# A change to a kernel

A Trainium2 kernel in raw Bass. Each change is traced through the code before it is run; then its result is given, and at the end why.

## The inputs

From the reference program:

~~~python
kernel_name = 'mk_recurrent_d1_jaxref_r2_1e5ea2'
~~~

The reference program's inputs, by name, type and shape:

~~~text
L0_attn_x: float32 [16, 1024, 512]
L0_attn_W_el: float32 [512, 24]
L0_attn_b_el: float32 [24]
L0_attn_W_le: float32 [24, 512]
L0_attn_b_le: float32 [512]
L0_ffn_router_w: float32 [8, 512]
L0_ffn_expert_weights: float32 [8, 512, 512]
~~~

## The kernel

This version passes the check below. Parts that the changes do not touch are left out, as marked.

~~~python
import math
from contextlib import ExitStack
import numpy as np
import concourse.bass as bass
from concourse import mybir
F32 = mybir.dt.float32
F16 = mybir.dt.float16
I32 = mybir.dt.int32
BF16 = mybir.dt.bfloat16
ALU = mybir.AluOpType
ACT = mybir.ActivationFunctionType
AXX = mybir.AxisListType.X
RMAX = bass.bass_isa.ReduceOp.max
P = 128
HALVES = 2
GOLAY_N, GOLAY_R = 24, 12
XS = 1024.0
CS = 16384.0
WS = 8192.0
EPS = 1e-5
INFO_W = 64
GT = 4
U = 4
FAR = 1 << 20
BLOCKS = (2, 4, 8, 16, 32)
def fourier_constants(E):
    H = E // 2
# ... lines 28 to 38 left out
    C = E // P
# ... lines 40 to 46 left out
def routing_constants(NE, cap, TB):
    pairs = [(a, b) for a in range(NE) for b in range(a + 1, NE)]
    first, second = np.asarray(pairs).T
    q = np.arange(len(pairs))
    ramp = NE - np.arange(NE)
    key = NE * (NE - first) + (NE - second)
    region = q * cap
    carry = np.tile(np.arange(TB) > 0, len(pairs))
    tile = np.arange(P)[:, None] + P * np.arange(2)[None, :]
    not_before = -(np.arange(P)[:, None] >= np.arange(P)[None, :]).astype(np.float64)
    same = np.concatenate([ramp, key, first, second, region, region // P, carry])
    return np.concatenate([np.broadcast_to(same, (P, same.size)), tile, not_before], axis=1)
def build(nc, x_in, W_el, b_el, W_le, b_le, router_w, experts, consts, out):
    B, S, E = x_in.shape
    NE = experts.shape[0]
    N = B * S
    T = N // P
    C = E // P
    H = E // 2
    CH = H // P
    NG = T // GT
    TB = U * GT
    R = T // TB
    NL = NE + GOLAY_N
    LH = 4
    NQ = NE * (NE - 1) // 2
    NT = -(-(T + NQ - 1) // U) * U
    TROWS = NQ * T + 2 * P
# ... lines 75 to 77 left out
    info_dram = nc.dram_tensor("token_info", (N, INFO_W), F32, kind="Internal").ap()
    info_tiles = info_dram.rearrange("(t p) w -> p t w", p=P)
    pair_tokens = nc.dram_tensor("pair_tokens", (TROWS, P), I32, kind="Internal").ap()
    pair_slots = pair_tokens.rearrange("r (c o) -> (r c) o", o=1)
    ctx = ExitStack()
    with ctx:
        def sb(name, shape, dt=F32):
            return ctx.enter_context(nc.sbuf_tensor(name, shape, dt))
        def sem(name):
            return ctx.enter_context(nc.semaphore(name))
# ... lines 88 to 92 left out
        CW = NE + 5 * NQ + NQ * TB + 2 + P
# ... lines 94 to 136 left out
        tile_tok = sb("tile_tok", [P, 2 * P], I32)
        tile_exp = sb("tile_exp", [1, 2, 2 * P], I32)
        gidx = sb("gidx", [P, U], I32)
        sidx = sb("sidx", [P, U], I32)
        small = sb("small", [P, 256])
        psum = ctx.enter_context(nc.psum_tensor("banks", [P, 8, 512], F32))
# ... lines 143 to 178 left out
        def two(t, i):
            return t[:, i:i + 2 * E].rearrange("p (s e) -> p s e", s=2)
        def two16(t, i):
            return t[:, i:i + E].bitcast(F16).rearrange("p (s e) -> p s e", s=2)
        x2 = xb[:, 0:U * E].rearrange("p (s e) -> p s e", s=U)
        raw2, uv2, o2, ysb2, s2, sg2 = (two(xb, U * E + 2 * E * i) for i in range(6))
        t2, z2, g2 = (two(arena, 2 * E * i) for i in range(3))
        hi2, lo2 = (two16(arena, 6 * E + E * i) for i in range(2))
        hl2 = arena[:, 8 * E:10 * E].bitcast(F16).rearrange("p (s v c e) -> p s v c e", s=2, v=2, c=C)
        bT2 = arena[0:96, 10 * E:10 * E + P].bitcast(BF16).rearrange("p (s e) -> p s e", s=2)
        inf2 = arena[:, 11 * E:11 * E + U * INFO_W].rearrange("p (s w) -> p s w", s=U)
        v, at = {}, 0
        for name, m in (("st", 12), ("mv", 4), ("ve", 2), ("sd", 2), ("r0", 2), ("rt", 2), ("mu", 5), ("cnt", 5), ("ly", 5),
                        ("D", 1), ("wD", 1), ("a", 1), ("b", 1), ("arg", C), ("ph", C), ("s1", C), ("q1", C), ("q2", C)):
            v[name] = small[:, at:at + m]
            at += m
        v["st"] = v["st"].rearrange("p (r k) -> p r k", r=2)
        v["mv"] = v["mv"].rearrange("p (r k) -> p r k", r=2)
        def sems(names):
            return [sem(x) for x in names.split()]
        ld_x01, ld_cst, ld_small, ld_router = sems("ld_x01 ld_cst ld_small ld_router")
        ld_w = [sem(f"ld_w{i}") for i in range(LH)]
        ld_x = [sem(f"ld_x{i}") for i in range(U)]
        dch, pch, d_ready, act_setup, filt_ready = sems("vector_chain pool_chain d_ready act_setup filt_ready")
        ident_ready, ones_ready, info_init, zeroed, far_ready, far_stored = sems(
            "ident_ready ones_ready info_init zeroed far_ready far_stored")
        c_mm, c_copied, c_lo_ready, m_mm, wel_ready, m_copied, rt_mm, wcat_raw, wmean_mm, wcat_ready, wle_ready = sems(
            "c_mm c_copied c_lo_ready m_mm wel_ready m_copied rt_mm wcat_raw wmean_mm wcat_ready wle_ready")
        amax_ready, amax_red, wscale_ready, wpm_ready, whi_ready, wlo_ready = sems(
            "amax_ready amax_red wscale_ready wpm_ready whi_ready wlo_ready")
        sort_init, iota_ready = sems("sort_init iota_ready")
        t1_done, t1_copied, mm1_done, latT_copied, back_done, lat_copied = sems(
            "t1_done t1_copied mm1_done latT_copied back_done lat_copied")
        stats_ready, aggr_ready, var_ready, sd_ready, newton, rstd_ready = sems(
            "stats_ready aggr_ready var_ready sd_ready newton rstd_ready")
        route_a, route_c, route_d, dx_ready, exp_ready, corr_ready, bits_copied = sems(
            "route_a route_c route_d dx_ready exp_ready corr_ready bits_copied")
        pairs_ready, rank_mm, slot_ready, scattered, info_ready, info_stored = sems(
            "pairs_ready rank_mm slot_ready scattered info_ready info_stored")
        slot_seen, latT_seen = sems("slot_seen latT_seen")
        rows_ready, rows_loaded, rows_float, rows_turned, exps_mm, tiles_ready = sems(
            "rows_ready rows_loaded rows_float rows_turned exps_mm tiles_ready")
        ld_x2 = [sem(f"ld_x2_{i}") for i in range(U)]
        stored = [sem(f"stored{i}") for i in range(2)]
        inf_init, gidx_ready, sidx_ready, raw_ready, uv_ready, hi_ready, split_ready = sems(
            "inf_init gidx_ready sidx_ready raw_ready uv_ready hi_ready split_ready")
        uvT_done, hl_ready, e_done, t_ready, z_ready, g_ready, y_done, y_copied, s_ready, sg_ready, o_ready = sems(
            "uvT_done hl_ready e_done t_ready z_ready g_ready y_done y_copied s_ready sg_ready o_ready")
        block = ctx.enter_context(nc.Block())
        def after(eng, s, v):
            if isinstance(v, int) and v <= 0:
                return
            eng.wait_ge(s, v)
        def rounds(eng, count, step, head=1):
            for i in range(head):
                for k in range(U):
                    step(i, k)
            with eng.Fori(head, count - 1) as i:
                for k in range(U):
                    step(i, k)
            for k in range(U):
                step(count - 1, k, last=True)
        def at(i, k, ahead):
            return i + (k + ahead) // U, (k + ahead) % U
        def later_than_first(i):
            return not (isinstance(i, int) and i == 0)
        @block.sync
        def _(sp):
# ... lines 247 to 263 left out
            def load(i, k):
                after(sp, t1_done, GT * ((i - 1) * U + k + 1))
                after(sp, stats_ready, (i - 1) * U + k + 1)
                sp.dma_start(xbuf[:, k], x_tiles[:, bass.ds((i * U + k) * GT, GT), :]).then_inc(ld_x[k], 16)
            for k in range(U):
                load(0, k)
# ... lines 270 to 273 left out
        def _(pool):
            G = nc.gpsimd
            n = [0]
            def link(ins):
                n[0] += 1
                ins.then_inc(pch, 1)
                pool.wait_ge(pch, n[0])
            G.memset(wle, 0.0).then_inc(zeroed, 1)
# ... lines 282 to 293 left out
            G.memset(info_bits[:, :, :, GOLAY_N:GOLAY_N + 1], 1.0).then_inc(info_init, 1)
            for half in range(NE // LH):
                pool.wait_ge(amax_ready, LH * (half + 1))
                hs = slice(LH * half, LH * half + LH)
                G.partition_all_reduce(amax_all[:, hs], amax[:, hs], P, RMAX).then_inc(amax_red, 1)
                for e in range(LH * half, LH * half + LH):
                    after(pool, whi_ready, e - 1)
                    after(pool, wlo_ready, e - 1)
                    r, w = raw[:, e % LH], wpm[:, e % 2]
                    G.tensor_tensor(w[:, 0:CH], r[:, 0:CH], r[:, CH:C], ALU.add)
                    G.tensor_tensor(w[:, CH:C], r[:, 0:CH], r[:, CH:C], ALU.subtract).then_inc(wpm_ready, 1)
            def scatter(i):
                pool.wait_ge(slot_ready, i + 1)
                pool.sem_inc(slot_seen, 1)
                for t in range(TB):
                    pool.indirect_dma_start(
                        out=pair_slots, out_offset=bass.IndirectOffsetOnAxis(ap=slot[:, 0, t:t + 1], axis=0),
                        in_=tok[:, 1, t:t + 1], in_offset=None).then_inc(scattered, 16)
            pool.wait_ge(far_stored, 16)
            scatter(0)
# ... lines 314 to 316 left out
            pool.wait_ge(scattered, 16 * T)
            pool.wait_ge(rows_ready, 1)
            for h in range(2):
                pool.indirect_dma_start(out=tokT[:, h], out_offset=None, in_=pair_tokens,
                                        in_offset=bass.IndirectOffsetOnAxis(ap=trow[:, h:h + 1], axis=0)).then_inc(rows_loaded, 16)
            G.memset(arena[:, 11 * E:11 * E + U * INFO_W], 0.0).then_inc(inf_init, 1)
            pool.wait_ge(inf_init, 1)
            pool.wait_ge(info_stored, 16 * R)
            def gather(k):
                tokens = bass.IndirectOffsetOnAxis(ap=gidx[:, k:k + 1], axis=0)
                pool.indirect_dma_start(out=x2[:, k], out_offset=None, in_=x_rows, in_offset=tokens,
                                        bounds_check=N - 1, oob_is_err=False).then_inc(ld_x2[k], 16)
                pool.indirect_dma_start(out=inf2[:, k], out_offset=None, in_=info_dram, in_offset=tokens,
                                        bounds_check=N - 1, oob_is_err=False).then_inc(ld_x2[k], 16)
            def scatter_out(k):
                pool.indirect_dma_start(out=out_rows, out_offset=bass.IndirectOffsetOnAxis(ap=sidx[:, k:k + 1], axis=0),
                                        in_=o2[:, k % 2], in_offset=None,
                                        bounds_check=N - 1, oob_is_err=False).then_inc(stored[k % 2], 16)
            def halves(i, k):
                j, b = i * U + k, k % 2
                pool.wait_ge(ld_x2[k], 32 * (i + 1))
                after(pool, uv_ready, j - 1)
                G.tensor_tensor(raw2[:, b, 0:H], x2[:, k, 0:H], x2[:, k, H:E], ALU.add)
                G.tensor_tensor(raw2[:, b, H:E], x2[:, k, 0:H], x2[:, k, H:E], ALU.subtract).then_inc(raw_ready, 1)
            def step(i, k, last=False):
                j, b = i * U + k, k % 2
                first = not later_than_first(i) and k == 0
                if not first:
                    pool.wait_ge(o_ready, j)
                    pool.wait_ge(sidx_ready, j)
                if not (last and k + 3 >= U):
                    pool.wait_ge(gidx_ready, j + 4)
                if not (last and k + 2 >= U):
                    halves(*at(i, k, 2))
                if not first:
                    scatter_out((k - 1) % U)
                if not (last and k + 3 >= U):
                    gather((k + 3) % U)
                pool.wait_ge(y_copied, j + 1)
                after(pool, sg_ready, j - 1)
                G.tensor_tensor(s2[:, b, 0:H], ysb2[:, b, 0:H], ysb2[:, b, H:E], ALU.add)
                G.tensor_tensor(s2[:, b, H:E], ysb2[:, b, 0:H], ysb2[:, b, H:E], ALU.subtract).then_inc(s_ready, 1)
                pool.wait_ge(sg_ready, j + 1)
                after(pool, stored[b], 16 * (i * (U // 2) + k // 2))
                G.tensor_tensor(o2[:, b], sg2[:, b], x2[:, k], ALU.add).then_inc(o_ready, 1)
            for k in range(3):
                pool.wait_ge(gidx_ready, k + 1)
                gather(k)
            halves(0, 0)
            halves(0, 1)
            rounds(pool, NT // U, step)
            pool.wait_ge(o_ready, NT)
            pool.wait_ge(sidx_ready, NT)
            scatter_out(U - 1)
            for b in range(2):
                pool.wait_ge(stored[b], 16 * (NT // 2))
        @block.scalar
        def _(act):
            act.wait_ge(d_ready, 1)
            nc.scalar.activation(v["sd"], v["ve"], ACT.Sqrt).then_inc(act_setup, 1)
            act.wait_ge(d_ready, 2)
            nc.scalar.activation(v["ly"], v["cnt"], ACT.Ln).then_inc(act_setup, 1)
            act.wait_ge(d_ready, 3)
            nc.scalar.activation(v["s1"], v["arg"], ACT.Sin, scale=0.5)
            nc.scalar.activation(v["q1"], v["arg"], ACT.Sin, scale=0.25)
            nc.scalar.activation(v["q2"], v["ph"], ACT.Sin, scale=0.5).then_inc(act_setup, 1)
            for s in range(2):
                act.wait_ge(c_mm, s + 1)
                cps = psum[:, s].rearrange("p (k h) -> p k h", k=CH)
                nc.scalar.activation(cf[:, s], cps, ACT.Copy)
                nc.scalar.activation(c_hi[:, s], cps, ACT.Copy).then_inc(c_copied, 1)
            act.wait_ge(m_mm, 1)
            nc.scalar.activation(msb, psum[:, 2, 0:C * GOLAY_N].rearrange("p (c n) -> p c n", c=C), ACT.Copy,
                                 scale=1.0 / CS).then_inc(m_copied, 1)
            act.wait_ge(rt_mm, 1)
            nc.scalar.activation(wcat[:, :, 0:NE], psum[:, 3, 0:C * NE].rearrange("p (c n) -> p c n", c=C),
                                 ACT.Copy).then_inc(m_copied, 1)
            for e in range(NE):
                act.wait_ge(wscale_ready, e // LH + 1)
                act.wait_ge(wpm_ready, e + 1)
                nc.scalar.activation(w_hi[:, e], wpm[:, e % 2], ACT.Copy, scale=wscale[:, e:e + 1]).then_inc(whi_ready, 1)
            def turn_copy(i, k, q):
                t = (i * U + k) * GT + q
                act.wait_ge(t1_done, t + 1)
                if q == 0:
                    after(act, mm1_done, i * U + k - 1)
                nc.scalar.activation(xT4[:, k % 2, :, q * P:(q + 1) * P], psum[:, q % 2].rearrange("p (c n) -> p c n", c=C),
                                     ACT.Copy).then_inc(t1_copied, 1)
            def latT_copy(i, k):
                g = i * U + k
                act.wait_ge(mm1_done, g + 1)
                after(act, back_done, g - 1)
                nc.scalar.activation(latT[:, k % 2], psum[:, 2], ACT.Copy).then_inc(latT_copied, 1)
            def exps(n):
                act.wait_ge(dx_ready, n + 1)
                nc.scalar.activation(ex, dl, ACT.Exp)
                nc.scalar.activation(e2, d2, ACT.Exp).then_inc(exp_ready, 1)
            def bits_copy(n):
                act.wait_ge(corr_ready, n + 1)
                after(act, info_stored, 16 * n)
                for c in range(3):
                    last = nc.scalar.activation(info_bits[:, :, c, 0:GOLAY_N], bits.rearrange("p n t -> p t n"), ACT.Copy)
                last.then_inc(bits_copied, 1)
            def info_store(n):
                act.wait_ge(info_ready, n + 1)
                act.wait_ge(bits_copied, n + 1)
                act.dma_start(info_tiles[:, bass.ds(n * TB, TB), :], info[:, :, :]).then_inc(info_stored, 16)
            def step1(i, k, last=False):
                ahead = not (last and k + 1 >= U)
                if later_than_first(i) and k == 1:
                    exps(i - 1)
                if ahead:
                    turn_copy(*at(i, k, 1), 0)
                latT_copy(i, k)
                if later_than_first(i) and k == 1:
                    bits_copy(i - 1)
                if ahead:
                    for q in range(1, GT):
                        turn_copy(*at(i, k, 1), q)
                if k == 2:
                    act.wait_ge(var_ready, i + 1)
                    nc.scalar.activation(rt1[:, 1], rt1[:, 0], ACT.Sqrt).then_inc(sd_ready, 1)
                if later_than_first(i) and k == 3:
                    info_store(i - 1)
            act.wait_ge(far_stored, 16)
            act.wait_ge(info_init, 1)
            for q in range(GT):
                turn_copy(0, 0, q)
            rounds(act, R, step1, head=2)
            exps(R - 1)
            bits_copy(R - 1)
            info_store(R - 1)
            def front(i, k):
                j, b = i * U + k, k % 2
                act.wait_ge(uvT_done, j + 1)
                after(act, y_done, j - 1)
                nc.scalar.activation(hl2[:, b], psum[:, 0].bitcast(F16).rearrange("p (v c n) -> p v c n", v=2, c=C), ACT.Copy)
                nc.scalar.activation(bT2[:, b], psum[0:96, 1, 0:P // 2].bitcast(BF16), ACT.Copy).then_inc(hl_ready, 1)
            def step(i, k, last=False):
                j, b = i * U + k, k % 2
                if not (last and k + 1 >= U):
                    front(*at(i, k, 1))
                act.wait_ge(e_done, 2 * j + 1)
                after(act, z_ready, j - 1)
                nc.scalar.activation(t2[:, b], psum[:, 4 + b], ACT.Identity, scale=inf2[:, k, 3:4],
                                     bias=inf2[:, k, 2:3]).then_inc(t_ready, 1)
                act.wait_ge(z_ready, j + 1)
                after(act, sg_ready, j - 1)
                nc.scalar.activation(g2[:, b], z2[:, b], ACT.Silu).then_inc(g_ready, 1)
                act.wait_ge(y_done, j + 1)
                after(act, s_ready, j - 1)
                nc.scalar.activation(ysb2[:, b], psum[:, 2 + b], ACT.Copy, scale=1.0 / (XS * CS)).then_inc(y_copied, 1)
            front(0, 0)
            rounds(act, NT // U, step)
        @block.vector
        def _(dve):
            n = [0]
            def link(ins):
                n[0] += 1
                ins.then_inc(dch, 1)
                dve.wait_ge(dch, n[0])
            def chain(s, base):
                c = [0]
                def link_in(ins):
                    c[0] += 1
                    ins.then_inc(s, 1)
                    dve.wait_ge(s, base + c[0])
                return link_in
            V = nc.vector
            dve.wait_ge(ld_x01, 16)
# ... lines 487 to 491 left out
            link(last)
            V.tensor_scalar(v["ve"], v["mv"][:, :, 1], EPS, None, ALU.add).then_inc(d_ready, 1)
            dve.wait_ge(act_setup, 1)
            link(V.reciprocal(v["r0"], v["sd"]))
# ... lines 496 to 499 left out
            for r in range(2):
                last = V.tensor_scalar(junk[:, r * E:(r + 1) * E], x01[:, r * E:(r + 1) * E], v["mv"][:, r, 0:1],
                                       v["r0"][:, r:r + 1], ALU.subtract, ALU.mult)
            link(last)
            for c, side in enumerate(BLOCKS):
                last = V.tensor_reduce(v["mu"][:, c:c + 1], junk[:, 0:side * side], AXX, ALU.add)
            link(last)
            for c, side in enumerate(BLOCKS):
                last = V.tensor_scalar(v["mu"][:, c:c + 1], v["mu"][:, c:c + 1], 1.0 / (side * side), None, ALU.mult)
            link(last)
            for c, side in enumerate(BLOCKS):
                link(V.tensor_scalar(x01[:, 0:side * side], junk[:, 0:side * side], v["mu"][:, c:c + 1], 0.0, ALU.is_gt,
                                     ALU.add, accum_out=v["cnt"][:, c:c + 1]))
            V.tensor_scalar(v["cnt"], v["cnt"], 1.0, None, ALU.max).then_inc(d_ready, 1)
            dve.wait_ge(ld_cst, 16)
            dve.wait_ge(act_setup, 2)
# ... lines 516 to 519 left out
            V.tensor_scalar(v["a"], v["D"], 0.5, 1.0, ALU.mult, ALU.add)
            V.tensor_scalar(v["b"], v["D"], 0.1, None, ALU.mult)
            link(V.tensor_tensor(v["ph"], ka, ka, ALU.mult))
            link(V.tensor_tensor(v["wD"], v["wD"], v["D"], ALU.mult))
            V.tensor_scalar(v["arg"], ka, v["a"], v["wD"], ALU.mult, ALU.add)
            link(V.scalar_tensor_tensor(v["ph"], v["ph"], v["b"], ka, ALU.mult, ALU.subtract))
            V.tensor_scalar(v["ph"], v["ph"], v["wD"], None, ALU.add).then_inc(d_ready, 1)
            dve.wait_ge(act_setup, 3)
            V.tensor_tensor(v["q1"], v["q1"], v["q1"], ALU.mult)
# ... lines 529 to 534 left out
            for c in range(C):
                last = V.tensor_scalar(tabf[:, c], tab[:, c], v["q1"][:, c:c + 1], 2.0 * CS, ALU.mult, ALU.mult)
            last.then_inc(filt_ready, 1)
            dve.wait_ge(ld_small, 16 * 8)
            V.tensor_tensor(welpm[:, 0:CH], welraw[:, 0:CH], welraw[:, CH:C], ALU.add)
            V.tensor_tensor(welpm[:, CH:C], welraw[:, 0:CH], welraw[:, CH:C], ALU.subtract).then_inc(wel_ready, 1)
            V.tensor_scalar(bel[:, :], bel[:, :], -1.0, None, ALU.mult)
            V.tensor_tensor(wlpm[:, 0:H], wle[:, 0:H], wle[:, H:E], ALU.add)
# ... lines 543 to 548 left out
            V.tensor_copy(wle3[32:64], wlm[32:64])
            V.tensor_tensor(wle3[64:96], wlr[64:96], wlm[64:96], ALU.subtract).then_inc(wle_ready, 1)
            for s in range(2):
                dve.wait_ge(c_copied, s + 1)
                V.tensor_tensor(c_lo[:, s], psum[:, s].rearrange("p (k h) -> p k h", k=CH), c_hi[:, s],
                                ALU.subtract).then_inc(c_lo_ready, 1)
            V.tensor_copy(nbefore[:, :], nbefore_c)
            V.tensor_copy(used[:, :], region_c).then_inc(sort_init, 1)
# ... lines 557 to 560 left out
            V.tensor_tensor(wcat[:, 0:CH, NE:NL], msb[:, 0:CH], msb[:, CH:C], ALU.add)
            V.tensor_tensor(wcat[:, CH:C, NE:NL], msb[:, 0:CH], msb[:, CH:C], ALU.subtract).then_inc(wcat_raw, 1)
            dve.wait_ge(wmean_mm, 1)
            V.tensor_tensor(wcat[:, :, 0:NL], wcat[:, :, 0:NL], psum[:, 4, 0:NL].unsqueeze(1).broadcast_to([P, C, NL]),
                            ALU.subtract).then_inc(wcat_ready, 1)
            for half_no in range(NE // LH):
                for e in range(LH * half_no, LH * half_no + LH):
# ... lines 568 to 575 left out
                ins = V.tensor_scalar(wscale[:, hs], wscale[:, hs], WS, None, ALU.mult)
                ins.then_inc(wscale_ready, 1)
                dve.wait_ge(wscale_ready, half_no + 1)
                for e in range(LH * half_no, LH * half_no + LH):
                    dve.wait_ge(whi_ready, e + 1)
                    V.scalar_tensor_tensor(w_lo[:, e], wpm[:, e % 2], wscale[:, e:e + 1], w_hi[:, e], ALU.mult,
                                           ALU.subtract).then_inc(wlo_ready, 1)
            def stats(i, k):
                dve.wait_ge(ld_x[k], 16 * (i + 1))
                for q in range(GT):
                    last = V.bn_stats(st6[:, k * GT + q], xbuf[:, k, q])
                last.then_inc(stats_ready, 1)
            def deviations(i):
                dve.wait_ge(stats_ready, U * (i + 1))
                V.tensor_copy(rt1[:, 3], st6[:, :, 0])
                for t in range(TB):
                    last = V.bn_aggr(mv1[:, t], st6[:, t])
                last.then_inc(aggr_ready, 1)
                dve.wait_ge(aggr_ready, i + 1)
                V.tensor_scalar(rt1[:, 0], mv1[:, :, 1], EPS, None, ALU.add).then_inc(var_ready, 1)
                V.tensor_scalar(mean2[:, :], mv1[:, :, 0], 2.0, None, ALU.mult)
            def inverse_root(i):
                ve, sd, r0, rt = (rt1[:, c] for c in range(4))
                link_n = chain(newton, 4 * i)
                dve.wait_ge(sd_ready, i + 1)
                link_n(V.reciprocal(r0, sd))
                link_n(V.tensor_tensor(rt, r0, r0, ALU.mult))
                link_n(V.tensor_tensor(rt, rt, ve, ALU.mult))
                link_n(V.tensor_scalar(rt, rt, -0.5, 1.5, ALU.mult, ALU.add))
                V.tensor_tensor(rstd[:, :], r0, rt, ALU.mult).then_inc(rstd_ready, 1)
            def over(a):
                return a.rearrange("p n t -> p t n")
            def each(a, m):
                return a.unsqueeze(1).broadcast_to([P, m, TB])
            def along(a, m):
                return a.unsqueeze(2).broadcast_to([P, m, TB])
            def choose(n):
# ... lines 613 to 635 left out
                lk(V.tensor_reduce(m2, over(l2), AXX, ALU.max))
                V.tensor_tensor(d2, m2, m1, ALU.subtract).then_inc(dx_ready, 1)
                lk(V.tensor_tensor(eq, l2, each(m2, NE), ALU.is_equal))
                lk(V.tensor_tensor(sc, eq, along(ramp, NE), ALU.mult))
# ... lines 640 to 677 left out
            def place(n):
# ... lines 679 to 681 left out
                dve.wait_ge(rank_mm, n + 1)
                V.tensor_scalar(tokf[:, :], tokf[:, :], float(P * TB), None, ALU.add)
                lk(V.tensor_tensor(totals[:, :, 0], totals[:, :, 0], used[:, :], ALU.add))
                lk(V.tensor_tensor_scan(ranks.rearrange("p q t -> p (q t)"), carry_c, psum[:, 7, 0:NQ * TB], 0.0,
# ... lines 686 to 689 left out
                lk(V.tensor_reduce(slotf, over(slots), AXX, ALU.add))
                after(dve, scattered, 16 * TB * n)
                V.tensor_copy(tok[:, 1, :], tokf[:, :])
                V.tensor_copy(slot[:, 0, :], slotf).then_inc(slot_ready, 1)
            def step1(i, k, last=False):
                later = later_than_first(i)
                if not (last and k + 1 >= U):
                    stats(*at(i, k, 1))
                if later and k == 0:
                    choose(i - 1)
                if later and k == 2:
                    weigh(i - 1)
                if k == 2:
                    deviations(i)
                if later and k == 3:
                    place(i - 1)
                if k == 3:
# ... lines 707 to 717 left out
            V.memset(tcmp[:, :, NQ:NQ + 1], 0.0)
            link(V.tensor_tensor(count, used[:, :], region_c, ALU.subtract))
            link(V.tensor_scalar(tiles, count, 1.0 / P, (P - 1) / (2.0 * P), ALU.mult, ALU.add))
            link(V.tensor_scalar(tiles, tiles, 8388608.0, None, ALU.add))
            link(V.tensor_scalar(tiles, tiles, 8388608.0, None, ALU.subtract))
            link(V.tensor_tensor_scan(end, tmul[:, 0], tiles, 0.0, ALU.mult, ALU.add))
            link(V.tensor_tensor(end, end, tiles, ALU.subtract))
            V.tensor_tensor(count, row_c, end, ALU.subtract)
            link(V.tensor_tensor(tcmp[:, :, 0:NQ], tile_c.unsqueeze(2).broadcast_to([P, 2, NQ]),
                                 end.unsqueeze(1).broadcast_to([P, 2, NQ]), ALU.is_ge))
            link(V.tensor_tensor(tone[:, :, :], tcmp[:, :, 0:NQ], tcmp[:, :, 1:NQ + 1], ALU.subtract))
            for c, values in enumerate((first_c, second_c, count)):
                link(V.tensor_tensor(tmul[:, :, :], tone[:, :, :], values.unsqueeze(1).broadcast_to([P, 2, NQ]), ALU.mult))
                link(V.tensor_reduce(tval[:, c], tmul[:, :, :], AXX, ALU.add))
            V.tensor_tensor(trow[:, :], tval[:, 2], tile_c, ALU.add).then_inc(rows_ready, 1)
            dve.wait_ge(exps_mm, 1)
            V.tensor_copy(tile_exp[:, :, :], psum[0:1, 1, 0:4 * P].rearrange("o (v t) -> o v t", v=2)).then_inc(tiles_ready, 1)
            dve.wait_ge(rows_loaded, 32)
            V.tensor_copy(tokTf[:, :, :], tokT[:, :, :]).then_inc(rows_float, 1)
            dve.wait_ge(rows_turned, 1)
            V.tensor_copy(tile_tok[:, :], psum[:, 0, 0:2 * P]).then_inc(tiles_ready, 1)
            def gidx_copy(i, k):
                V.tensor_copy(gidx[:, k:k + 1], tile_tok[:, bass.ds(i * U + k, 1)]).then_inc(gidx_ready, 1)
            def split(i, k):
                j, b = i * U + k, k % 2
                dve.wait_ge(raw_ready, j + 1)
                after(dve, uvT_done, j - 1)
                V.tensor_scalar(uv2[:, b, 0:H], raw2[:, b, 0:H], inf2[:, k, 0:1], inf2[:, k, 1:2], ALU.subtract, ALU.mult)
                V.tensor_scalar(uv2[:, b, H:E], raw2[:, b, H:E], inf2[:, k, 1:2], None, ALU.mult).then_inc(uv_ready, 1)
                dve.wait_ge(uv_ready, j + 1)
                V.tensor_copy(hi2[:, b], uv2[:, b]).then_inc(hi_ready, 1)
                dve.wait_ge(hi_ready, j + 1)
                V.tensor_tensor(lo2[:, b], uv2[:, b], hi2[:, b], ALU.subtract).then_inc(split_ready, 1)
            def step(i, k, last=False):
                j, b = i * U + k, k % 2
                if not (last and k + 2 >= U):
                    split(*at(i, k, 2))
                if not last:
                    gidx_copy(*at(i, k, 4))
                dve.wait_ge(e_done, 2 * j + 2)
                dve.wait_ge(t_ready, j + 1)
                after(dve, g_ready, j - 1)
                V.scalar_tensor_tensor(z2[:, b], psum[:, 6 + b], inf2[:, k, 4:5], t2[:, b], ALU.mult,
                                       ALU.add).then_inc(z_ready, 1)
                dve.wait_ge(s_ready, j + 1)
                dve.wait_ge(g_ready, j + 1)
                after(dve, o_ready, j - 1)
                V.tensor_tensor(sg2[:, b], s2[:, b], g2[:, b], ALU.mult).then_inc(sg_ready, 1)
                V.tensor_copy(sidx[:, k:k + 1], tile_tok[:, bass.ds(j, 1)]).then_inc(sidx_ready, 1)
            dve.wait_ge(tiles_ready, 2)
            for k in range(U):
                gidx_copy(0, k)
            split(0, 0)
            split(0, 1)
            rounds(dve, NT // U, step)
        @block.tensor
        def _(pe):
            mm = nc.tensor.matmul
            pe.wait_ge(ident_ready, 2)
            pe.wait_ge(ld_router, 16)
            for c in range(C):
                last = nc.tensor.transpose(psum[:, 3, c * NE:(c + 1) * NE], rtr[:, c * P:(c + 1) * P], ident[0:NE, 0:NE])
            last.then_inc(rt_mm, 1)
            pe.wait_ge(filt_ready, 1)
            for s in range(2):
                for ih in range(CH):
                    for kc in range(CH):
# ... lines 785 to 803 left out
            def turn(i, k, q):
                t = (i * U + k) * GT + q
                if q == 0:
                    pe.wait_ge(ld_x[k], 16 * (i + 1))
                after(pe, t1_copied, t - 1)
                for c in range(C):
                    last = nc.tensor.transpose(psum[:, q % 2, c * P:(c + 1) * P], xbuf[:, k, q, c * P:(c + 1) * P], ident[:, :])
                last.then_inc(t1_done, 1)
            def logits(i, k):
                g = i * U + k
                pe.wait_ge(t1_copied, GT * (g + 1))
                after(pe, latT_copied, g)
                for c in range(C):
                    last = mm(psum[:, 2], wcat[:, c], xT4[:, k % 2, c], start=(c == 0), stop=(c == C - 1))
                last.then_inc(mm1_done, 1)
            def turn_back(i, k):
                pe.wait_ge(latT_copied, i * U + k + 1)
                after(pe, lat_copied, 2 * i)
                pe.sem_inc(latT_seen, 1)
                for q in range(GT):
                    t = k * GT + q
                    col = t % (TB // 2) * NL
                    last = nc.tensor.transpose(psum[:, 4 + t // (TB // 2), col:col + NL], latT[0:NL, k % 2, q * P:(q + 1) * P],
                                               ident[0:NL, 0:NL])
                last.then_inc(back_done, 1)
            def rank(n):
                pe.wait_ge(pairs_ready, n + 1)
                onehot = pairs.rearrange("p q t -> p (q t)")
                mm(psum[:, 6, 0:NQ * TB], nbefore[:, :], onehot, start=True, stop=True)
                mm(psum[:, 7, 0:NQ * TB], ones[:, :], onehot, start=True, stop=True).then_inc(rank_mm, 1)
            def step1(i, k, last=False):
                ahead = not (last and k + 1 >= U)
                nxt = at(i, k, 1)
                if ahead:
                    turn(*nxt, 0)
# ... lines 839 to 843 left out
                if ahead:
                    turn(*nxt, 3)
                if later_than_first(i) and k == 2:
                    rank(i - 1)
            pe.wait_ge(sort_init, 1)
# ... lines 849 to 860 left out
            for h in range(2):
                last = nc.tensor.transpose(psum[:, 0, h * P:(h + 1) * P], tokTf[:, h], ident[:, :])
            last.then_inc(rows_turned, 1)
            pe.wait_ge(tiles_ready, 2)
            pe.wait_ge(wlo_ready, NE)
            def front(i, k):
                j, b = i * U + k, k % 2
                pe.wait_ge(split_ready, j + 1)
                after(pe, hl_ready, j)
                nc.tensor.transpose(psum[0:96, 1, 0:P // 2].bitcast(BF16), inf2[:, k, 16:64].bitcast(BF16), ident_b[:, :])
                turned = psum[:, 0].bitcast(F16).rearrange("p (v c n) -> p v c n", v=2, c=C)
                for v_, part in enumerate((hi2, lo2)):
                    for c in range(C):
                        last = nc.tensor.transpose(turned[:, v_, c], part[:, b, c * P:(c + 1) * P], ident_h[:, :])
                last.then_inc(uvT_done, 1)
            def step(i, k, last=False):
                j, b = i * U + k, k % 2
                which = [pe.value_load(tile_exp[0:1, c, bass.ds(j, 1)], min_val=0, max_val=NE - 1) for c in range(2)]
                if not (last and k + 1 >= U):
                    front(*at(i, k, 1))
                pe.wait_ge(hl_ready, j + 1)
                hi, lo = hl2[:, b, 0], hl2[:, b, 1]
                for c_, e in enumerate(which):
                    ps = psum[:, 4 + 2 * c_ + b]
                    after(pe, z_ready, j - 1)
                    for c in range(C):
                        wh = w_hi[:, bass.ds(e, 1), c].rearrange("p o n -> p (o n)")
                        wl = w_lo[:, bass.ds(e, 1), c].rearrange("p o n -> p (o n)")
                        mm(ps, hi[:, c], wh, start=(c == 0), stop=False)
                        mm(ps, hi[:, c], wl, start=False, stop=False)
                        end = mm(ps, lo[:, c], wh, start=False, stop=(c == C - 1))
                    end.then_inc(e_done, 1)
                after(pe, y_copied, j - 1)
                yb = psum[:, 2 + b]
                mm(yb, bT2[:, b], wle3[:, :], start=True, stop=False)
                for s in range(2):
                    ys = yb[:, s * H:(s + 1) * H]
                    for kc in range(CH):
                        c = s * CH + kc
                        mm(ys, hi[:, c], c_hi[:, s, kc], start=False, stop=False)
                        mm(ys, hi[:, c], c_lo[:, s, kc], start=False, stop=False)
                        end = mm(ys, lo[:, c], c_hi[:, s, kc], start=False, stop=(s == 1 and kc == CH - 1))
                end.then_inc(y_done, 1)
            front(0, 0)
            rounds(pe, NT // U, step)
_INS = ["L0_attn_x", "L0_attn_W_el", "L0_attn_b_el", "L0_attn_W_le", "L0_attn_b_le", "L0_ffn_router_w",
        "L0_ffn_expert_weights"]
def kernel(**inputs):
    import concourse.bacc as bacc
    from concourse.bass_utils import run_bass_kernel_spmd as run
    nc = bacc.Bacc("TRN2", target_bir_lowering=False, num_devices=1)
    arrays, args = {}, []
    for name in _INS:
        a = np.ascontiguousarray(inputs[name])
        arrays[f"in_{name}"] = a
        args.append(nc.dram_tensor(f"in_{name}", a.shape, mybir.dt.from_np(a.dtype), kind="ExternalInput").ap())
# ... lines 917 to 921 left out
    args.append(nc.dram_tensor("in_consts", table.shape, F32, kind="ExternalInput").ap())
    args.append(nc.dram_tensor("out_0", shape, F32, kind="ExternalOutput").ap())
# ... lines 924 to 927 left out
~~~

## The check

Each version is built for the chip and then run in the instruction-level simulator with its race detector on. The run must end, and the outputs must be finite and agree with the reference within bounds. A version can fail by a data race, a semaphore race, a deadlock, NaN or inf, wrong values, a read of memory that it has not written, or a refusal by the build. The simulator fills memory that was never written with NaN and refuses most reads of bytes that still belong to an earlier tile.

## Change 1, to the kernel above

~~~diff
--- before.py
+++ after.py
@@ -215,7 +215,7 @@
             "route_a route_c route_d dx_ready exp_ready corr_ready bits_copied")
         pairs_ready, rank_mm, slot_ready, scattered, info_ready, info_stored = sems(
             "pairs_ready rank_mm slot_ready scattered info_ready info_stored")
-        slot_seen, latT_seen = sems("slot_seen latT_seen")
+        slot_seen, latT_seen, o_seen = sems("slot_seen latT_seen o_seen")
         rows_ready, rows_loaded, rows_float, rows_turned, exps_mm, tiles_ready = sems(
             "rows_ready rows_loaded rows_float rows_turned exps_mm tiles_ready")
         ld_x2 = [sem(f"ld_x2_{i}") for i in range(U)]
@@ -332,42 +332,23 @@
                 pool.indirect_dma_start(out=out_rows, out_offset=bass.IndirectOffsetOnAxis(ap=sidx[:, k:k + 1], axis=0),
                                         in_=o2[:, k % 2], in_offset=None,
                                         bounds_check=N - 1, oob_is_err=False).then_inc(stored[k % 2], 16)
-            def halves(i, k):
-                j, b = i * U + k, k % 2
-                pool.wait_ge(ld_x2[k], 32 * (i + 1))
-                after(pool, uv_ready, j - 1)
-                G.tensor_tensor(raw2[:, b, 0:H], x2[:, k, 0:H], x2[:, k, H:E], ALU.add)
-                G.tensor_tensor(raw2[:, b, H:E], x2[:, k, 0:H], x2[:, k, H:E], ALU.subtract).then_inc(raw_ready, 1)
             def step(i, k, last=False):
                 j, b = i * U + k, k % 2
-                first = not later_than_first(i) and k == 0
-                if not first:
-                    pool.wait_ge(o_ready, j)
-                    pool.wait_ge(sidx_ready, j)
-                if not (last and k + 3 >= U):
-                    pool.wait_ge(gidx_ready, j + 4)
-                if not (last and k + 2 >= U):
-                    halves(*at(i, k, 2))
-                if not first:
-                    scatter_out((k - 1) % U)
-                if not (last and k + 3 >= U):
-                    gather((k + 3) % U)
-                pool.wait_ge(y_copied, j + 1)
-                after(pool, sg_ready, j - 1)
-                G.tensor_tensor(s2[:, b, 0:H], ysb2[:, b, 0:H], ysb2[:, b, H:E], ALU.add)
-                G.tensor_tensor(s2[:, b, H:E], ysb2[:, b, 0:H], ysb2[:, b, H:E], ALU.subtract).then_inc(s_ready, 1)
                 pool.wait_ge(sg_ready, j + 1)
                 after(pool, stored[b], 16 * (i * (U // 2) + k // 2))
                 G.tensor_tensor(o2[:, b], sg2[:, b], x2[:, k], ALU.add).then_inc(o_ready, 1)
-            for k in range(3):
+                pool.wait_ge(sidx_ready, j + 1)
+                if not last:
+                    pool.wait_ge(gidx_ready, j + U + 1)
+                pool.wait_ge(o_ready, j + 1)
+                pool.sem_inc(o_seen, 1)
+                if not last:
+                    gather(k)
+                scatter_out(k)
+            for k in range(U):
                 pool.wait_ge(gidx_ready, k + 1)
                 gather(k)
-            halves(0, 0)
-            halves(0, 1)
             rounds(pool, NT // U, step)
-            pool.wait_ge(o_ready, NT)
-            pool.wait_ge(sidx_ready, NT)
-            scatter_out(U - 1)
             for b in range(2):
                 pool.wait_ge(stored[b], 16 * (NT // 2))
         @block.scalar
@@ -454,18 +435,18 @@
                 nc.scalar.activation(bT2[:, b], psum[0:96, 1, 0:P // 2].bitcast(BF16), ACT.Copy).then_inc(hl_ready, 1)
             def step(i, k, last=False):
                 j, b = i * U + k, k % 2
-                if not (last and k + 1 >= U):
-                    front(*at(i, k, 1))
                 act.wait_ge(e_done, 2 * j + 1)
                 after(act, z_ready, j - 1)
                 nc.scalar.activation(t2[:, b], psum[:, 4 + b], ACT.Identity, scale=inf2[:, k, 3:4],
                                      bias=inf2[:, k, 2:3]).then_inc(t_ready, 1)
+                if not (last and k + 1 >= U):
+                    front(*at(i, k, 1))
                 act.wait_ge(z_ready, j + 1)
                 after(act, sg_ready, j - 1)
                 nc.scalar.activation(g2[:, b], z2[:, b], ACT.Silu).then_inc(g_ready, 1)
                 act.wait_ge(y_done, j + 1)
                 after(act, s_ready, j - 1)
-                nc.scalar.activation(ysb2[:, b], psum[:, 2 + b], ACT.Copy, scale=1.0 / (XS * CS)).then_inc(y_copied, 1)
+                nc.scalar.activation(ysb2[:, b, 0:H], psum[:, 2 + b, H:E], ACT.Copy, scale=1.0 / (XS * CS)).then_inc(y_copied, 1)
             front(0, 0)
             rounds(act, NT // U, step)
         @block.vector
@@ -740,30 +721,38 @@
                 V.tensor_copy(gidx[:, k:k + 1], tile_tok[:, bass.ds(i * U + k, 1)]).then_inc(gidx_ready, 1)
             def split(i, k):
                 j, b = i * U + k, k % 2
+                dve.wait_ge(ld_x2[k], 32 * (i + 1))
+                V.tensor_tensor(raw2[:, b, 0:H], x2[:, k, 0:H], x2[:, k, H:E], ALU.add).then_inc(raw_ready, 1)
+                V.tensor_tensor(uv2[:, b, H:E], x2[:, k, 0:H], x2[:, k, H:E], ALU.subtract)
                 dve.wait_ge(raw_ready, j + 1)
+                V.tensor_scalar(uv2[:, b, 0:H], raw2[:, b, 0:H], inf2[:, k, 0:1], None, ALU.subtract).then_inc(uv_ready, 1)
+                dve.wait_ge(uv_ready, j + 1)
                 after(dve, uvT_done, j - 1)
-                V.tensor_scalar(uv2[:, b, 0:H], raw2[:, b, 0:H], inf2[:, k, 0:1], inf2[:, k, 1:2], ALU.subtract, ALU.mult)
-                V.tensor_scalar(uv2[:, b, H:E], raw2[:, b, H:E], inf2[:, k, 1:2], None, ALU.mult).then_inc(uv_ready, 1)
-                dve.wait_ge(uv_ready, j + 1)
-                V.tensor_copy(hi2[:, b], uv2[:, b]).then_inc(hi_ready, 1)
+                V.tensor_scalar(hi2[:, b], uv2[:, b], inf2[:, k, 1:2], None, ALU.mult).then_inc(hi_ready, 1)
                 dve.wait_ge(hi_ready, j + 1)
-                V.tensor_tensor(lo2[:, b], uv2[:, b], hi2[:, b], ALU.subtract).then_inc(split_ready, 1)
+                V.scalar_tensor_tensor(lo2[:, b], uv2[:, b], inf2[:, k, 1:2], hi2[:, b], ALU.mult,
+                                       ALU.subtract).then_inc(split_ready, 1)
             def step(i, k, last=False):
                 j, b = i * U + k, k % 2
+                dve.wait_ge(t_ready, j + 1)
+                after(dve, g_ready, j - 1)
+                dve.wait_ge(e_done, 2 * j + 2)
+                V.scalar_tensor_tensor(z2[:, b], psum[:, 6 + b], inf2[:, k, 4:5], t2[:, b], ALU.mult,
+                                       ALU.add).then_inc(z_ready, 1)
                 if not (last and k + 2 >= U):
                     split(*at(i, k, 2))
                 if not last:
-                    gidx_copy(*at(i, k, 4))
-                dve.wait_ge(e_done, 2 * j + 2)
-                dve.wait_ge(t_ready, j + 1)
-                after(dve, g_ready, j - 1)
-                V.scalar_tensor_tensor(z2[:, b], psum[:, 6 + b], inf2[:, k, 4:5], t2[:, b], ALU.mult,
-                                       ALU.add).then_inc(z_ready, 1)
+                    gidx_copy(i + 1, k)
+                V.tensor_copy(sidx[:, k:k + 1], tile_tok[:, bass.ds(j, 1)]).then_inc(sidx_ready, 1)
+                dve.wait_ge(y_copied, j + 1)
+                for half, sign in enumerate((ALU.add, ALU.subtract)):
+                    ins = V.scalar_tensor_tensor(s2[:, b, half * H:(half + 1) * H], psum[:, 2 + b, 0:H], 1.0 / (XS * CS),
+                                                 ysb2[:, b, 0:H], ALU.mult, sign)
+                ins.then_inc(s_ready, 1)
+                after(dve, o_ready, j - 1)
+                dve.wait_ge(g_ready, j + 1)
                 dve.wait_ge(s_ready, j + 1)
-                dve.wait_ge(g_ready, j + 1)
-                after(dve, o_ready, j - 1)
                 V.tensor_tensor(sg2[:, b], s2[:, b], g2[:, b], ALU.mult).then_inc(sg_ready, 1)
-                V.tensor_copy(sidx[:, k:k + 1], tile_tok[:, bass.ds(j, 1)]).then_inc(sidx_ready, 1)
             dve.wait_ge(tiles_ready, 2)
             for k in range(U):
                 gidx_copy(0, k)
@@ -876,13 +865,9 @@
             def step(i, k, last=False):
                 j, b = i * U + k, k % 2
                 which = [pe.value_load(tile_exp[0:1, c, bass.ds(j, 1)], min_val=0, max_val=NE - 1) for c in range(2)]
-                if not (last and k + 1 >= U):
-                    front(*at(i, k, 1))
-                pe.wait_ge(hl_ready, j + 1)
                 hi, lo = hl2[:, b, 0], hl2[:, b, 1]
-                for c_, e in enumerate(which):
+                def expert(c_, e):
                     ps = psum[:, 4 + 2 * c_ + b]
-                    after(pe, z_ready, j - 1)
                     for c in range(C):
                         wh = w_hi[:, bass.ds(e, 1), c].rearrange("p o n -> p (o n)")
                         wl = w_lo[:, bass.ds(e, 1), c].rearrange("p o n -> p (o n)")
@@ -890,7 +875,14 @@
                         mm(ps, hi[:, c], wl, start=False, stop=False)
                         end = mm(ps, lo[:, c], wh, start=False, stop=(c == C - 1))
                     end.then_inc(e_done, 1)
-                after(pe, y_copied, j - 1)
+                after(pe, t_ready, j - 1)
+                pe.wait_ge(hl_ready, j + 1)
+                expert(0, which[0])
+                if not (last and k + 1 >= U):
+                    front(*at(i, k, 1))
+                after(pe, z_ready, j - 1)
+                expert(1, which[1])
+                after(pe, s_ready, j - 1)
                 yb = psum[:, 2 + b]
                 mm(yb, bT2[:, b], wle3[:, :], start=True, stop=False)
                 for s in range(2):
~~~

### Trace

1. The hunks in order.
- Semaphores: `o_seen` is new.
- Pool: `halves` and the `s2` work go. Four gathers run ahead instead of three, and `gather(k)` and `scatter_out(k)` move to the end of step j.
- ACT: `front` moves after `t2`. Only `psum[:, 2 + b, H:E]` is copied, into `ysb2[:, b, 0:H]`.
- DVE `split`: it computes `raw2` and `uv2` itself and folds the scale into `hi2` and `lo2`.
- DVE `step`: `z2` comes first, `sidx` moves up, and `s2` is made from PSUM and `ysb2`.
- PE: `front` goes between the experts. The bank 4+b guard becomes `t_ready`, bank 6+b keeps `z_ready`, and bank 2+b takes `s_ready`.

2. `o_seen` is incremented after `pool.wait_ge(o_ready, j + 1)`, and no printed line waits on it. No wait can be met by a wrong increment of it.

3. Gathers. The prelude waits `gidx_ready` 1..4, which `gidx_copy(0, k)` supplies. In step j DVE's copy brings the count to j+5, and Pool waits `j + U + 1`, the same number. Step 0 uses 5, and step NT-5 uses NT. The last round neither copies nor gathers. Is `gidx[:, k]` overwritten while gather j reads it? DVE passed `ld_x2[k]` at 32*(i+1) in `split(j)`, two steps before `gidx_copy(i+1, k)`.

4. Can `gather(k)` overwrite live rows? Pool has waited `sg_ready` j+1, hence z2(j), t2(j), both experts, the transpose of `inf2`, and DVE's split(j). Its own read of `x2` in the `o2` add is covered by `o_ready` j+1. Pool no longer waits for `ld_x2` before that add, but `sg_ready` comes from DVE, which did. PE and ACT inherit the load through `split_ready` and `e_done`. Each `ld_x2[k]` has only one pair of loads in flight, so its count of 32 means both landed.

5. Split, for tile t, runs in step t-2. `raw2` low is x_low + x_high, and `uv2` high is the difference. After `raw_ready` t+1 the mean is subtracted from the low half, and after `uv_ready` t+1 the whole `uv2` is read. The difference instruction has no increment, but it precedes the `uv_ready` producer on a strict FIFO. `hi2` is `uv2` times column 1 and `lo2` is the same product minus `hi2`, so the algebra matches the old form in both halves.

6. Does `uv2[b]` get rewritten before lo2(t-2) has read it? Step t-2 first waits `e_done` 2(t-2)+2. That follows PE's transposes of tile t-2, which waited `split_ready` t-1. The read is finished. For `hi2` and `lo2`, `after(dve, uvT_done, t - 1)` covers PE's reads of tile t-2. At tiles 0 and 1, DVE has waited `rows_turned`, which follows PE's phase-one reads of `xb`.

7. PSUM, tile j. Bank 4+b: PE waits `t_ready` j-1, so t2(j-2) has finished. Bank 6+b: `z_ready` j-1 covers z2(j-2). Bank 2+b: `s_ready` j-1 covers DVE's read of tile j-2, and that read followed `y_copied`, so ACT's read is covered too. ACT and DVE do not read bank 2+b together, because DVE waits `y_copied` j+1. Banks 0 and 1: front(j+1) starts after `hl_ready` j+1. `hl2` of tile j+1 is written after `y_done` j, which ends PE's use for tile j-1.

8. Values of `s2`: psum low * scale, plus or minus `ysb2` (the scaled high half), is the old sum and difference. Each instruction has one PSUM tensor input, which is what the Trainium skill's PSUM page allows for VectorE. `ysb2[b]` is rewritten after `s_ready` j-1. `g2` and `s2` are protected by `sg_ready` j-1, the latter through `y_copied`. `sg2` is protected by `o_ready` j-1, and `z2` by `g_ready` j-1.

9. Deadlock, middle trip j. DVE's `t_ready` j+1 needs PE expert 0, then ACT front(j) in step j-1, PE front(j) in step j-1, and DVE split(j) in step j-2: all earlier. `e_done` 2j+2 needs front(j+1), whose split was made in step j-1. Split(j+2) needs gather j+2 from Pool step j-2, which needs sg(j-2), `sidx_ready` j-1 and `gidx_ready` j+3, all from DVE step j-2. `y_copied` j+1 needs z2(j) and `s_ready` j-1. In trip 0, splits 0 and 1 are made ahead, and split(2) uses a prelude gather. In the last round the skipped splits and fronts match. No cycle appears.

10. `sidx[:, k]` now precedes `after(dve, o_ready, j - 1)`. Can it overwrite the indices of scatter j-4? In most steps split(j+2) first waits for gather j+2, issued in Pool step j-2 after o2(j-2), and that add waited `stored` for scatter j-4. Closed there by full completion.

11. In the last round at k=2 and k=3 no split runs. For j = NT-2 DVE knows `o_ready` NT-4, hence o2(NT-5), whose `stored` wait reaches scatter NT-7. That chain does not show the completion of scatter NT-6. For j = NT-1 scatter NT-5 is unconfirmed. Both scatters were issued by Pool before the later add that DVE waited for: scatter NT-6 before o2(NT-5), and scatter NT-5 before o2(NT-4). The skill's DMA page says SWDGE descriptors, addresses included, are computed on GPSIMD's Q7 cores. Its GPSIMD page says an instruction completes only when all eight cores are done and each core takes its instructions in order. The index bytes are therefore consumed before that add's `o_ready`. A detector that held the index read until DMA completion would object, and the Trainium skill does not say how it is counted.

12. Output side: `o2[b]` waits 16*(j//2) on `stored[b]`, exactly the earlier scatters of that parity. `scatter_out(k)` waits `o_ready` j+1 and `sidx_ready` j+1. The final waits total NT/2 per parity.

13. Every count and value closes. The riskiest access is the early `sidx` write in the last two steps. It is closed by `ld_x2` elsewhere and by `o_ready` with issue-time index reading there. The forecast is a pass, with a data race on `sidx` as the main alternative.

Verdict before the run: it passes the check (chance of passing: 64 in 100).

### Result

The version failed with a data race.

~~~text
RaceCondition: Single-core race (core 0)
WRITE(sidx) without proper synchronization with prior op READ(sidx) that updates stored1 to 1216, but this WRITE only waited on stored1 >= 1200.
Prior Instruction I-561 :  PL DMACopy out=[dt.float32@out_0_set:[[512, 16384], [1, 512]]] in=[dt.float32@xbuf_set+4608:[[8192, 128], [1, 512]], dt.int32@sidx_set+3:[[4, 128], [1, 1]], R[Pool_val_16383_559]] queue=qPoolDynamic mode=Copy oob_is_err=False cce_op=AluOpType.bypass single_packet=False ant_dge_precooked=False  update:S[stored1]+=16
Current Instruction I-2392 : DVE TensorCopy out=[dt.int32@sidx_set+3:[[4, 128], [1, 1]]] in=[dt.int32@tile_tok_set+155:[[256, 128], [1, 1]]]  update:S[sidx_ready]++1
~~~

## Trying a fix

Step 11 names this overwrite. `sidx_set+3` with `tile_tok_set+155` is j = NT-1 = 155; its `stored1` 1216 is scatter 151, while 1200 reaches only 149. The write can follow `o_ready` j-1: o2(j-2) waited for scatter j-4. The same move covers j = 154.

~~~diff
--- before.py
+++ after.py
@@ -744,5 +744,4 @@
                 if not last:
                     gidx_copy(i + 1, k)
-                V.tensor_copy(sidx[:, k:k + 1], tile_tok[:, bass.ds(j, 1)]).then_inc(sidx_ready, 1)
                 dve.wait_ge(y_copied, j + 1)
                 for half, sign in enumerate((ALU.add, ALU.subtract)):
@@ -751,4 +750,5 @@
                 ins.then_inc(s_ready, 1)
                 after(dve, o_ready, j - 1)
+                V.tensor_copy(sidx[:, k:k + 1], tile_tok[:, bass.ds(j, 1)]).then_inc(sidx_ready, 1)
                 dve.wait_ge(g_ready, j + 1)
                 dve.wait_ge(s_ready, j + 1)
~~~

At j = 155 the moved write follows `o_ready` 154, hence o2(153), which waited for `stored1` 1216; at j = 154 the same chain reaches `stored0` 1216. The count of `sidx_ready` is unchanged. No cycle is added: Pool waits for `sg_ready` j+1 before `sidx_ready` j+1, and DVE already needed that `o_ready`. The remaining risk is a second race in the reordered split or PSUM accesses that the first stop hid. Chance of passing: 90 in 100.

The patched version passed the check.

The run confirms that the write of `sidx` placed after `after(dve, o_ready, j - 1)` passes; the patched version was not run on a chip. The patch cures the missing order with a wait that DVE already had. It gives up the copy's place ahead of the `s2` work in each step, though only the last step lacked order; the copy still precedes `sg2`. The message shows j = 155 alone.

## Why change 1 failed

The rule comes from the message: the checker holds the scatter's read of its offsets until that scatter's own completion increment, so a rewrite needs to be ordered after that increment.

In the passing kernel the copy stood after `after(dve, o_ready, j - 1)`, and so behind Pool's `stored[b]` wait in tile j-2, which reaches scatter j-4. On a chip, harm is unclear: the Trainium skill's DMA page says that Q7 cores compute SWDGE descriptors, which alone does not date the release of the index bytes.

The trace in hindsight. Step 11 found the pair and its missing completion, then closed it with "The index bytes are therefore consumed before that add's `o_ready`". This assumed that a later Pool addition ends an earlier indirect DMA's read of its offsets.

`scatter_out` increments only `stored[k % 2]`, and the Trainium skill's DMA page gives the completion semaphore as the ordering that a kernel author has.

Step 11's premise that each core takes its instructions in order is sound. So is its premise that an addition completes only when all eight cores are done, so its completion comes after each core's share of the earlier scatter. The false part is to count the DMA's read of its offsets as finished there: for the checker it lasts until the writer is ordered after the scatter's own increment of `stored[k % 2]`.

Step 13 rests on the same assumption where it calls the early write in the last two steps closed by `o_ready`, and its forecast of a pass falls with it. The data race on `sidx` that it names as the main alternative is what the run reported.

To carry over. When a rewrite of an indirect DMA's offset buffer moves ahead of a wait, recompute which DMA completion count still covers it, especially in last-round steps where skipped loads supplied the order. Later compute on the issuing engine does not replace that count for the checker.
